# A change to a kernel

A Trainium2 kernel in raw Bass. Each change is traced through the code before it is run; then its result is given, and at the end why.

## The inputs

The reference program's inputs, by name, type and shape:

~~~text
x: float32 [32, 256, 256]
ctx_1024: float32 [32, 256, 256]
mask_BxSxS2_fk0: float32 [32, 256, 256]
L0_xattn_Wq: float32 [256, 256]
L0_xattn_bq: float32 [256]
L0_xattn_Wk: float32 [256, 256]
L0_xattn_bk: float32 [256]
L0_xattn_Wv: float32 [256, 256]
L0_xattn_bv: float32 [256]
L0_xattn_Wo: float32 [256, 256]
L0_xattn_bo: float32 [256]
L0_xattn_Wg: float32 [256, 256]
L0_xattn_bg: float32 [256]
L0_xattn_W1: float32 [1024, 256]
L0_xattn_b1: float32 [1024]
L0_xattn_W2: float32 [256, 1024]
L0_xattn_b2: float32 [256]
L0_xattn_g1: float32 [256]
L0_xattn_be1: float32 [256]
L0_xattn_g2: float32 [256]
L0_xattn_be2: float32 [256]
L1_xattn_qkv_w: float32 [768, 256]
L1_xattn_sa_out_w: float32 [256, 256]
L1_xattn_sa_out_b: float32 [256]
L1_xattn_r_w1: float32 [128, 256]
L1_xattn_r_b1: float32 [128]
L1_xattn_r_w2: float32 [1, 128]
L1_xattn_r_b2: float32 [1]
L1_xattn_ca_in_w: float32 [768, 256]
L1_xattn_ca_in_b: float32 [768]
L1_xattn_ca_out_w: float32 [256, 256]
L1_xattn_ca_out_b: float32 [256]
L1_xattn_ff_w1: float32 [1024, 256]
L1_xattn_ff_b1: float32 [1024]
L1_xattn_ff_w2: float32 [256, 1024]
L1_xattn_ff_b2: float32 [256]
L1_xattn_n1_g: float32 [256]
L1_xattn_n1_b: float32 [256]
L1_xattn_n2_g: float32 [256]
L1_xattn_n2_b: float32 [256]
L1_xattn_n3_g: float32 [256]
L1_xattn_n3_b: float32 [256]
~~~

## The kernel

This version passes the check below.

~~~python
from contextlib import ExitStack
import numpy as np
import concourse.bass as bass
from concourse import mybir
F32 = mybir.dt.float32
F32R = mybir.dt.float32r
BF16 = mybir.dt.bfloat16
FP16 = mybir.dt.float16
ACT = mybir.ActivationFunctionType
ALU = mybir.AluOpType
AX = mybir.AxisListType
P = 128
B, S, D = 32, 256, 256
H, HD = 16, 16
HH = H // 2
TT = S // P
KC = D // P
FF = 1024
NQ = FF // D
BLOCK = 64
NBLK = S // BLOCK
EPS = 1e-5
UNIT = KC * D
QSLOTS = (0, 1, 2, 0, 1, 0)
KSLOTS = (0, 0, 0, 1, 1, 2)
ROWS = len(QSLOTS) * HD
VC = 3 * HD + 1
BLOCKED = 1e30
FUTURE = 3e38
UNITS = (["q0", "k0", "v0", "o0", "g0"] + [f"up0_{i}" for i in range(NQ)] + [f"down0_{i}" for i in range(NQ)]
         + ["q1", "k1", "v1", "o1", "q2", "k2", "v2", "o2"]
         + [f"up1_{i}" for i in range(NQ)] + [f"down1_{i}" for i in range(NQ)])
U = {n: i for i, n in enumerate(UNITS)}
NORM_OF = {"q0": 0, "k0": 0, "v0": 0, "q1": 2, "k1": 2, "v1": 2, "q2": 3}
NORM_OF.update({f"up0_{i}": 1 for i in range(NQ)})
NORM_OF.update({f"up1_{i}": 4 for i in range(NQ)})
SCALE_OF = {"q0": -0.25, "q1": -0.0625, "q2": -0.25}
BIASED = [n for n in UNITS if n in NORM_OF] + ["k2", "v2"]
BCOL = {n: 2 * i for i, n in enumerate(BIASED)}
NBC = 2 * len(BIASED)
GAIN0 = NBC
SHIFT0 = GAIN0 + 2 * 5
RB1, RW2, RB2 = SHIFT0 + 10, SHIFT0 + 11, SHIFT0 + 12
NSMALL = RB2 + 1
USES = {
    0: [("tr0", 2), ("qk0", 2), ("v", 2), ("qk1", 2)],
    1: [("tro", 0), ("trc", 1), ("out", 0), ("tr1", 1)] + [(f"up{q}", 1) for q in range(NQ)]
       + [("down", 0), ("tr2", 1), ("qk0", 0), ("v", 1), ("qk1", 0)],
    2: [("tro", 2), ("out", 2), ("tr3", 2), ("v", 2), ("qk0", 2), ("qk1", 2)],
    3: [("tro", 0), ("out", 1), ("tr4", 0)] + [(f"up{q}", 0) for q in range(NQ)] + [("down", 1)],
}
NU = {k: len(v) for k, v in USES.items()}
IDX = {k: {n: i for i, (n, _) in enumerate(v)} for k, v in USES.items()}
BANK = {k: {n: b for n, b in v} for k, v in USES.items()}
TRS = {0: ["tr0"], 1: ["tro", "trc", "tr1", "tr2"], 2: ["tro", "tr3"], 3: ["tro", "tr4"]}
CHAIN = {1: 0, 3: 0, 0: 1, 2: 1}
RING = {(0, 0): 0, (0, 1): 1, (1, 0): 2, (1, 1): 0, (2, 0): 1, (2, 1): 2}
FFN_LAYER = {1: 0, 3: 1}
EXP_LAG, TURN_LAG, SPLIT_LAG, AV_LAG, OUT_LAG = 1, 2, 3, 4, 5
GROUP = 4
NG = H // GROUP
HEADS = [(0, 0), (1, -1), (2, -2)]
CHAINS = [[(3, -3), (1, 0)], [(0, 1), (2, -1)]]
BUILDS = [(0, 1), (1, 0), (2, -1)]
NORMS = [(4, -3), (1, 0), (0, 1), (2, 0), (3, -1)]
FILL = {
    0: [(1, "qk1", 1), (5, "tro", 3), (6, "out", 3), (6, "v", 2), (7, "stats4", 3), (8, "norm4", 3), (9, "tr4", 3),
        (9, "qk0", 2), (10, "up0", 3), (11, "up1", 3), (12, "down0", 3), (13, "up2", 3), (14, "down1", 3),
        (14, "qk1", 2), (15, "up3", 3)],
    1: [(0, "carryc", "c"), (1, "down2", 3), (3, "down3", 3), (5, "tro", 1), (6, "trc", 1), (6, "mask", 0),
        (7, "out", 1), (8, "stats1", 1), (9, "norm1", 1), (10, "tr1", 1), (10, "stats0", 0), (11, "up0", 1),
        (11, "norm0", 0), (12, "tr0", 0), (12, "up1", 1), (13, "down0", 1), (14, "qk0", 0), (14, "carry", 2),
        (15, "up2", 1)],
    2: [(0, "v", 0), (1, "down1", 1), (2, "qk1", 0), (3, "up3", 1), (5, "tro", 2), (5, "down2", 1), (6, "out", 2),
        (7, "down3", 1), (8, "stats2", 1), (9, "norm2", 1), (10, "tr2", 1), (10, "stats3", 2), (11, "norm3", 2),
        (12, "qk0", 1), (13, "tr3", 2), (14, "v", 1)],
}
OFFSET = {0: {1: -1, 2: -2, 3: -3}, 1: {3: -3, 1: 0, 0: 1, 2: -2, "c": -1}, 2: {0: 1, 1: 0, 2: -1}}
class Seq:
    def __init__(self, reg, off):
        self.reg, self.off = reg, off
    def __add__(self, n):
        return Seq(self.reg, self.off + n)
    def count(self, per, k):
        n = self.off * per + k
        return n if self.reg is None else self.reg * per + n
    def index(self):
        return self.off if self.reg is None else self.reg + self.off
def wait(eng, sem, value):
    if not isinstance(value, int) or value > 0:
        eng.wait_ge(sem, value)
def program(nc, x, ctx_in, mask, weights, small, rows, rw1, out):
    with ExitStack() as stack:
        def sb(name, shape, dt=F32):
            return stack.enter_context(nc.sbuf_tensor(name, shape, dt))
        def ps(name, shape):
            return stack.enter_context(nc.psum_tensor(name, shape, F32))
        made = {}
        def sem(name):
            if name not in made:
                made[name] = stack.enter_context(nc.semaphore(name))
            return made[name]
        WH = sb("WH", [P, len(UNITS) * UNIT], F32R)
        WL = sb("WL", [P, len(UNITS) * UNIT], F32R)
        QS = [sb(f"QS{r}", [ROWS, HH, S], BF16) for r in range(3)]
        KS = [sb(f"KS{r}", [ROWS, HH, S], BF16) for r in range(3)]
        X = [sb(f"X{n}", [P, TT, D]) for n in range(5)]
        ctx_tok = sb("ctx_tok", [P, TT, D])
        mask_add = [sb("mask_add0", [P, TT, S]), sb("mask_add1", [P, TT, S])]
        xhat = sb("xhat", [P, TT, D])
        XH, XL = [[sb(f"X{w}{n}", [P, KC, S], F32R) for n in range(2)] for w in "HL"]
        CH, CL = [[sb(f"C{w}{n}", [P, KC, S], F32R) for n in range(2)] for w in "HL"]
        parts = [sb(f"parts{c}", [P, 3, 2, S], BF16) for c in range(2)]
        rest = sb("rest", [P, TT, D])
        V = [sb(f"V{a}", [P, TT, H, VC], BF16) for a in range(3)]
        PR = sb("PR", [P, 4, TT, S])
        nmax = sb("nmax", [P, 4, TT])
        PH = [sb(f"PH{n}", [P, KC, TT, P], FP16) for n in range(2)]
        PL = [sb(f"PL{n}", [P, KC, TT, P], FP16) for n in range(2)]
        osum = sb("osum", [P, TT * GROUP, HD])
        orec = sb("orec", [P, TT * GROUP])
        o_tok = sb("o_tok", [P, TT, D])
        hf = sb("hf", [P, KC, S])
        hh = [sb(f"hh{n}", [P, KC, S], F32R) for n in range(2)]
        hl = [sb(f"hl{n}", [P, KC, S], F32R) for n in range(2)]
        R = sb("R", [P, 5, D])
        ident = sb("ident", [P, P])
        smalls = sb("smalls", [P, NSMALL])
        bcol = sb("bcol", [P, NBC])
        bn = sb("bn", [P, TT, 6])
        mv = sb("mv", [P, TT, 2])
        veps = sb("veps", [P, TT])
        rstd = sb("rstd", [P, TT])
        mhalf = sb("mhalf", [P, TT])
        kmean = sb("kmean", [P, KC, NBLK])
        rhid = sb("rhid", [P, NBLK])
        keep = sb("keep", [P, NBLK])
        keep_q = sb("keep_q", [P, TT])
        stage = PR
        wfull = [hf, X[3]]
        bvb = xhat
        keep_k = xhat
        router_w1 = X[4][:, 0, :].rearrange("p (c f) -> p c f", c=KC)
        router_w2 = X[4][:, 1, 0:P]
        SC = [ps(f"SC{n}", [P, TT, S]) for n in range(2)]
        PT = [ps(f"PT{n}", [P, KC, TT, P]) for n in range(2)]
        AV = ps("AV", [P, TT * GROUP, VC])
        T = [ps(f"T{n}", [P, 2, S]) for n in range(3)]
        def wait_apart(eng, *waits):
            waits = [(m, v if isinstance(v, int) else eng.to_reg(v)) for m, v in waits]
            eng.wait_ge(sem("small_loaded"), 16)
            for m, v in waits:
                wait(eng, m, v)
        def w_in(W, unit, kc, lo=0, n=D):
            at = U[unit] * UNIT + kc * D + lo
            return W[:, at:at + n]
        x_v = x.rearrange("b (t p) d -> b p t d", p=P)
        c_v = ctx_in.rearrange("b (t p) d -> b p t d", p=P)
        m_v = mask.rearrange("b (t p) d -> b p t d", p=P)
        o_v = out.rearrange("b (t p) d -> b p t d", p=P)
        def exists(seq):
            return seq.reg is not None or 0 <= seq.off < B
        def back(order, what, seq):
            at = [w for w, _ in order].index(what)
            turn = seq + -order[at][1]
            for _ in range(4 * len(order)):
                at -= 1
                if at < 0:
                    at, turn = at + len(order), turn + -1
                if exists(turn + order[at][1]):
                    return order[at][0], turn + order[at][1]
            return None
        def stream(eng, loop, attn_step, piece, shift=0):
            def turn(i):
                prev = back(HEADS, 0, i) if exists(i + -3) else None
                work = [(H * n + at + shift, name, k, i + OFFSET[a][k])
                        for n, (a, _) in enumerate(HEADS) for at, name, k in FILL[a]]
                if i.reg is None and i.off == 1:
                    work.append((5 + shift, "router", None, Seq(None, 0)))
                work.sort(key=lambda w: w[0])
                for n, (a, off) in enumerate(HEADS):
                    cur = (a, i + off) if exists(i + off) else None
                    for s in range(H):
                        attn_step(cur, prev, s)
                        for at, name, k, seq in work:
                            if at == H * n + s and exists(seq):
                                piece(name, k, seq)
                    prev = cur
            for n in range(-1, 3):
                turn(Seq(None, n))
            with loop(3, B - 1) as i:
                turn(Seq(i, 0))
            for n in range(B - 1, B + 3):
                turn(Seq(None, n))
        def head(cur, prev, s, lag):
            if s - lag >= 0:
                return None if cur is None else (*cur, s - lag)
            return None if prev is None else (*prev, H + s - lag)
        def before(a, seq, h, n):
            if h - n >= 0:
                return a, seq, h - n
            old = back(HEADS, a, seq)
            return None if old is None else (*old, H + h - n)
        def low_before(k, name, seq):
            names = {0: ["qk0", "v", "qk1"], 1: ["qk0", "v", "qk1"], 2: ["v", "qk0", "qk1"]}
            n = names[k].index(name) - 1
            if n < 0:
                old = back(BUILDS, k, seq)
                if old is None:
                    return sem("qk_low0"), 0
                (k, seq), n = old, 2
            name = names[k][n]
            if name == "v":
                return sem(f"v_low{k}"), seq.count(1, 1)
            return sem(f"qk_low{k}"), seq.count(2, int(name[2]) + 1)
        def reader_of_scores(a):
            return sem(f"exp_done{a}") if a == 2 else sem(f"min_done{a}")
        def bank_free(eng, k, name, seq):
            n, bank = IDX[k][name], BANK[k][name]
            earlier = [i for i in range(n) if USES[k][i][1] == bank]
            if earlier:
                wait(eng, sem(f"t{k}_freed"), seq.count(NU[k], earlier[-1] + 1))
            else:
                old = back(CHAINS[CHAIN[k]], k, seq)
                if old:
                    pk, pseq = old
                    last = max(i for i in range(NU[pk]) if USES[pk][i][1] == bank)
                    wait(eng, sem(f"t{pk}_freed"), pseq.count(NU[pk], last + 1))
        def mm_done(k, name, seq):
            return sem(f"t{k}_product"), seq.count(NU[k], IDX[k][name] + 1)
        def freed(k, name, seq):
            return sem(f"t{k}_freed"), seq.count(NU[k], IDX[k][name] + 1)
        def tr_high(k, name, seq):
            return sem(f"t{k}_tr_high"), seq.count(len(TRS[k]), TRS[k].index(name) + 1)
        X_OF_NORM = {0: 0, 1: 1, 2: 2, 3: 3, 4: 4}
        TR_OF_NORM = {0: (0, "tr0"), 1: (1, "tr1"), 2: (1, "tr2"), 3: (2, "tr3"), 4: (3, "tr4")}
        def x_ready(eng, n, seq):
            if n == 0:
                wait(eng, sem("x_loaded"), seq.count(16, 16))
            else:
                k, name = {1: (1, "out"), 2: (1, "down"), 3: (2, "out"), 4: (3, "out")}[n]
                wait(eng, *freed(k, name, seq))
        units = list(UNITS)
        block = stack.enter_context(nc.Block())
        @block.sync
        def _(sp):
            def sp_wait(semaphore, value):
                wait_apart(sp, (semaphore, value))
            sp.dma_start(smalls[:, :], small).then_inc(sem("small_loaded"), 16)
            sp.dma_start(R[:, :, :], rows[:, 0:5, :]).then_inc(sem("rows_loaded"), 16)
            sp.dma_start(xhat[:, 1, :], rows[:, 5, :]).then_inc(sem("bg_loaded"), 16)
            sp.dma_start(router_w1, rw1).then_inc(sem("rw1_loaded"), 16)
            for n in range(len(units)):
                if n >= 4:
                    sp.wait_ge(sem("w_split"), n - 3)
                sp.dma_start(stage[:, n % 4, :, :], weights[n].rearrange("p (a b) -> p a b", a=KC)).then_inc(
                    sem(f"w_loaded{n % 4}"), 16)
            def load_x(seq):
                sp_wait(*freed(1, "out", seq + -1))
                sp.dma_start(X[0][:, :, :], x_v[seq.index()]).then_inc(sem("x_loaded"), 16)
            def load_mask(seq):
                sp_wait(sem("min_done0"), seq.count(H, 0))
                sp.dma_start(mask_add[0][:, :, :], m_v[seq.index()]).then_inc(sem("mask_loaded"), 16)
            def load_ctx(seq):
                sp_wait(*mm_done(1, "trc", seq + -1))
                sp.dma_start(ctx_tok[:, :, :], c_v[seq.index()]).then_inc(sem("ctx_loaded"), 16)
            def stacks(a, c, seq):
                sp_wait(sem(f"qk_low{a}"), seq.count(2, c + 1))
                at = 2 * [w for w, _ in HEADS].index(a) + c
                turn = seq + -dict(HEADS)[a]
                for n in (at - 3, at - 6, at - 9):
                    old, off = HEADS[n % 6 // 2]
                    user = turn + (n // 6 + off)
                    if exists(user):
                        sp_wait(sem(f"scores_done{old}"), user.count(H, H if n % 2 else HH))
                        break
                r = RING[(a, c)]
                for slot, (pq, pk) in enumerate(zip(QSLOTS, KSLOTS)):
                    at = slice(slot * HD, (slot + 1) * HD)
                    sp.dma_start(QS[r][at, :, :], parts[c][:, pq, 0, :]).then_inc(sem(f"stack{a}_{c}"), 16)
                    sp.dma_start(KS[r][at, :, :], parts[c][:, pk, 1, :]).then_inc(sem(f"stack{a}_{c}"), 16)
            PLAN = {
                (0, 0): [("stack", 1, 0, -1)],
                (0, 8): [("stack", 1, 1, -1)],
                (1, 0): [("mask", 1), ("stack", 2, 0, -2)],
                (1, 5): [("store", -3)],
                (1, 7): [("ctx", 1)],
                (1, 8): [("x", 1), ("stack", 2, 1, -2)],
                (2, 0): [("stack", 0, 0, 1)],
                (2, 8): [("stack", 0, 1, 1)],
            }
            def step(a, s, i):
                for what, *args, off in PLAN.get((a, s), []):
                    seq = i + off
                    if not exists(seq):
                        continue
                    if what == "stack":
                        stacks(*args, seq)
                    elif what == "store":
                        sp_wait(*freed(3, "down", seq))
                        sp.dma_start(o_v[seq.index()], X[4][:, :, :]).then_inc(sem("stored"), 16)
                    else:
                        {"mask": load_mask, "ctx": load_ctx, "x": load_x}[what](seq)
            def turn(i):
                for a, _ in HEADS:
                    for s in range(H):
                        step(a, s, i)
            for n in range(-1, 3):
                turn(Seq(None, n))
            with sp.Fori(3, B - 1) as i:
                turn(Seq(i, 0))
            for n in range(B - 1, B + 3):
                turn(Seq(None, n))
            sp.wait_ge(sem("stored"), 16 * B)
        @block.gpsimd
        def _(pool):
            pool.memset(ident[:, :], 0.0).then_inc(sem("pool_zeroed"), 1)
            pool.memset(mask_add[1][:, :, :], 0.0).then_inc(sem("pool_zeroed"), 1)
            pool.memset(mhalf[:, :], -0.5).then_inc(sem("pool_zeroed"), 1)
            for a in range(3):
                pool.memset(V[a][:, :, :, 3 * HD:VC], 1.0).then_inc(sem("ones_set"), 1)
            pool.wait_ge(sem("pool_zeroed"), 3)
            pool.affine_select(out=ident[:, :], in_=ident[:, :], compare_op=ALU.not_equal, fill=1.0, base=0,
                               pattern=[[-1, P]], channel_multiplier=1).then_inc(sem("ident_ready"), 1)
            for t in range(TT):
                pool.affine_select(out=mask_add[1][:, t, :], in_=mask_add[1][:, t, :], compare_op=ALU.is_ge,
                                   fill=FUTURE, base=P * t, pattern=[[-1, S]],
                                   channel_multiplier=1).then_inc(sem("causal_ready"), 1)
            def attn_step(cur, prev, s):
                pass
            def piece(name, k, seq):
                if name == "mask":
                    wait_apart(pool, (sem("mask_loaded"), seq.count(16, 16)))
                    pool.tensor_scalar(mask_add[0][:, :, :], mask_add[0][:, :, :], 1.0, -1e9, ALU.subtract,
                                       ALU.mult).then_inc(sem("mask_made"), 1)
                elif name == "carryc":
                    wait_apart(pool, freed(1, "trc", seq), mm_done(2, "qk1", seq + -1))
                    pool.tensor_copy(CH[1][:, :, :], CH[0][:, :, :])
                    pool.tensor_copy(CL[1][:, :, :], CL[0][:, :, :]).then_inc(sem("ctx_carried"), 1)
                elif name == "carry":
                    wait(pool, sem("ln3_xhat"), seq.count(1, 1))
                    wait(pool, sem("stored"), seq.count(16, 0))
                    row = R[:, 3, :].unsqueeze(1).to_broadcast([P, TT, D])
                    pool.tensor_tensor(X[4][:, :, :], X[3][:, :, :], row, ALU.add).then_inc(sem("x_biased3"), 1)
                elif name.startswith("stats"):
                    n = int(name[5])
                    wait_apart(pool, (sem(f"ln{n}_moments"), seq.count(1, 1)))
                    pool.tensor_scalar_add(veps[:, :], mv[:, :, 1], EPS).then_inc(sem(f"ln{n}_veps"), 1)
                    wait(pool, sem(f"ln{n}_veps"), seq.count(1, 1))
                    pool.tensor_tensor(rstd[:, :], veps[:, :], mhalf[:, :], ALU.pow).then_inc(sem(f"ln{n}_rstd"), 1)
                elif name.startswith("norm"):
                    n = int(name[4])
                    if n == 3:
                        return
                    xn = X[X_OF_NORM[n]]
                    wait(pool, sem(f"ln{n}_xhat"), seq.count(1, 1))
                    row = R[:, n, :].unsqueeze(1).to_broadcast([P, TT, D])
                    pool.tensor_tensor(xn[:, :, :], xn[:, :, :], row, ALU.add).then_inc(sem(f"x_biased{n}"), 1)
                elif name in ("qk0", "qk1"):
                    c = int(name[2])
                    wait(pool, sem(f"qk_mid{k}"), seq.count(2, c + 1))
                    pool.tensor_tensor(parts[c][:, 2, :, :], rest[:, :, :], parts[c][:, 1, :, :],
                                       ALU.subtract).then_inc(sem(f"qk_low{k}"), 1)
                elif name == "v":
                    wait(pool, sem(f"v_mid{k}"), seq.count(1, 1))
                    pool.tensor_tensor(V[k][:, :, :, 2 * HD:3 * HD], rest[:, :, :].rearrange("p t (h f) -> p t h f", f=HD),
                                       V[k][:, :, :, HD:2 * HD], ALU.subtract).then_inc(sem(f"v_low{k}"), 1)
                elif name in ("up0", "up1", "up2", "up3"):
                    q = int(name[2])
                    wait(pool, sem(f"h_high{k}"), seq.count(NQ, q + 1))
                    pool.tensor_tensor(hl[q % 2][:, :, :], hf[:, :, :], hh[q % 2][:, :, :],
                                       ALU.subtract).then_inc(sem(f"h_low{k}"), 1)
            stream(pool, pool.Fori, attn_step, piece)
        @block.scalar
        def _(act):
            def attn_step(cur, prev, s):
                at = head(cur, prev, s, SPLIT_LAG)
                if at:
                    a, seq, h = at
                    wait(act, sem(f"turned{a}"), seq.count(H, h + 1))
                    old = before(a, seq, h, 2)
                    if old:
                        wait(act, sem(f"av_done{old[0]}"), old[1].count(H, old[2] + 1))
                    if a == 1:
                        act.activation(PH[h % 2][:, 0, :, :], PT[h % 2][:, 0, :, :], ACT.Copy)
                        act.activation(PH[h % 2][:, 1, 1, :], PT[h % 2][:, 1, 1, :], ACT.Copy).then_inc(
                            sem(f"p_high{a}"), 1)
                    else:
                        act.activation(PH[h % 2][:, :, :, :], PT[h % 2][:, :, :, :], ACT.Copy).then_inc(
                            sem(f"p_high{a}"), 1)
                at = head(cur, prev, s, EXP_LAG)
                if at:
                    a, seq, h = at
                    wait(act, sem(f"min_done{a}"), seq.count(H, h + 1))
                    if a == 2:
                        old = before(a, seq, h, 4)
                        if old:
                            wait(act, sem(f"turned{old[0]}"), old[1].count(H, old[2] + 1))
                    for qt in range(TT):
                        n = P if a == 1 and qt == 0 else S
                        src = SC[h % 2][:, qt, 0:n] if a == 2 else PR[:, h % 4, qt, 0:n]
                        ins = act.activation(PR[:, h % 4, qt, 0:n], src, ACT.Exp,
                                             bias=nmax[:, h % 4, qt:qt + 1], scale=-1.0)
                    ins.then_inc(sem(f"exp_done{a}"), 1)
            def piece(name, k, seq):
                if name.startswith("tr"):
                    wait(act, *mm_done(k, name, seq))
                    dst = CH[0] if name == "trc" else XH[CHAIN[k]]
                    if name == "trc":
                        wait(act, sem("ctx_carried"), seq.count(1, 0))
                    act.activation(dst[:, :, :], T[BANK[k][name]][:, :, :], ACT.Copy).then_inc(sem(f"t{k}_tr_high"), 1)
                elif name in ("qk0", "qk1"):
                    c = int(name[2])
                    wait(act, *mm_done(k, name, seq))
                    old = back(BUILDS, k, seq)
                    if old:
                        wait(act, sem(f"stack{old[0]}_{c}"), old[1].count(192, 192))
                    for side, w in enumerate("qk"):
                        b = BCOL[f"{w}{k}"] + c
                        ins = act.activation(parts[c][:, 0, side, :], T[BANK[k][name]][:, side, :], ACT.Identity,
                                             bias=bcol[:, b:b + 1])
                    ins.then_inc(sem(f"qk_high{k}"), 1)
                elif name == "v":
                    wait(act, *mm_done(k, name, seq))
                    wait(act, sem(f"av_done{k}"), seq.count(H, 0))
                    act.activation(V[k][:, :, :, 0:HD],
                                   T[BANK[k][name]][:, :, :].rearrange("p t (h f) -> p t h f", f=HD),
                                   ACT.Copy).then_inc(sem(f"v_high{k}"), 1)
                elif name in ("up0", "up1", "up2", "up3"):
                    q = int(name[2])
                    wait(act, *mm_done(k, name, seq))
                    if q:
                        wait(act, sem(f"h_low{k}"), seq.count(NQ, q))
                    else:
                        old = back(CHAINS[0], k, seq)
                        if old:
                            wait(act, sem(f"h_low{old[0]}"), old[1].count(NQ, NQ))
                    for j in range(KC):
                        b = BCOL[f"up{FFN_LAYER[k]}_{q}"] + j
                        ins = act.activation(hf[:, j, :], T[BANK[k][name]][:, j, :], ACT.Relu,
                                             bias=bcol[:, b:b + 1])
                    ins.then_inc(sem(f"t{k}_freed"), 1)
                elif name == "router":
                    act.wait_ge(sem("router_hidden"), 1)
                    act.activation(rhid[:, :], T[1][:, 0, 0:NBLK], ACT.Relu,
                                   bias=smalls[:, RB1:RB1 + 1]).then_inc(sem("router_relu"), 1)
            stream(act, act.Fori, attn_step, piece)
        @block.vector
        def _(dve):
            dve.wait_ge(sem("small_loaded"), 16)
            dve.wait_ge(sem("rows_loaded"), 16)
            dve.wait_ge(sem("bg_loaded"), 16)
            dve.tensor_tensor(R[:, 0, :], R[:, 0, :], xhat[:, 1, :], ALU.add).then_inc(sem("row0_summed"), 1)
            for n, u in enumerate(units):
                dve.wait_ge(sem(f"w_loaded{n % 4}"), 16 * (n // 4 + 1))
                st, full = stage[:, n % 4, :, :], wfull[n % 2]
                if n >= 2:
                    dve.wait_ge(sem("w_split"), n - 1)
                for kc in range(KC):
                    g = GAIN0 + 2 * NORM_OF[u] + kc if u in NORM_OF else None
                    scale = SCALE_OF.get(u, 1.0)
                    if g is None:
                        ins = dve.tensor_copy(full[:, kc, :], st[:, kc, :])
                    else:
                        ins = dve.tensor_scalar(full[:, kc, :], st[:, kc, :], smalls[:, g:g + 1], scale,
                                                ALU.mult, ALU.mult)
                ins.then_inc(sem("w_folded"), 1)
                dve.wait_ge(sem("w_folded"), n + 1)
                at = slice(n * UNIT, (n + 1) * UNIT)
                flat = full[:, :, :].rearrange("p a b -> p (a b)")
                dve.tensor_copy(WH[:, at], flat).then_inc(sem("w_high"), 1)
                if u in BCOL:
                    dve.wait_ge(sem("w_high"), n + 1)
                    c0 = BCOL[u]
                    if u in NORM_OF:
                        dve.wait_ge(sem("bias_product"), 1 + [v for v in units if v in NORM_OF].index(u))
                        dve.tensor_tensor(bcol[:, c0:c0 + 2], T[0][:, 0, c0:c0 + 2], smalls[:, c0:c0 + 2],
                                          ALU.add).then_inc(sem("bias_col"), 1)
                    else:
                        dve.tensor_copy(bcol[:, c0:c0 + 2], smalls[:, c0:c0 + 2]).then_inc(sem("bias_col"), 1)
                    nb = 1 + [v for v in units if v in BCOL].index(u)
                    if u in SCALE_OF:
                        dve.wait_ge(sem("bias_col"), nb)
                        dve.tensor_scalar_mul(bcol[:, c0:c0 + 2], bcol[:, c0:c0 + 2],
                                              SCALE_OF[u]).then_inc(sem("bias_scaled"), 1)
                    if u[0] == "v":
                        a = int(u[1])
                        dve.wait_ge(sem("bias_col"), nb)
                        if a:
                            dve.wait_ge(sem("row_product"), a)
                        else:
                            dve.wait_ge(sem("row0_summed"), 1)
                        for kc in range(KC):
                            ins = dve.tensor_copy(bvb[:, kc, 0:P], bcol[:, c0 + kc:c0 + kc + 1].to_broadcast([P, P]))
                        ins.then_inc(sem("bv_spread"), 1)
                if u[0] == "o":
                    a = int(u[1])
                    r = (0, 2, 3)[a]
                    dve.wait_ge(sem("row_product"), a + 1)
                    if a == 0:
                        dve.wait_ge(sem("row0_summed"), 1)
                    dve.tensor_tensor(R[:, r, :], T[1][:, 0, :], R[:, r, :], ALU.add).then_inc(sem("row_ready"), 1)
                dve.wait_ge(sem("w_high"), n + 1)
                dve.tensor_tensor(WL[:, at], flat, WH[:, at], ALU.subtract).then_inc(sem("w_split"), 1)
            dve.wait_ge(sem("w_split"), len(units))
            dve.wait_ge(sem("row_ready"), 3)
            dve.wait_ge(sem("bias_scaled"), 3)
            dve.wait_ge(sem("bias_col"), len(BIASED))
            dve.tensor_copy(keep[:, 0:1], smalls[:, 0:1]).then_inc(sem("start_done"), 1)
            def attn_step(cur, prev, s):
                at = head(cur, prev, s, 0)
                if at:
                    a, seq, h = at
                    scores = (sem(f"scores_done{a}"), seq.count(H, h + 1))
                    if a == 2:
                        wait(dve, *scores)
                        dve.tensor_reduce(nmax[:, h % 4, :], SC[h % 2][:, :, :], axis=AX.X,
                                          op=ALU.min).then_inc(sem("min_done2"), 1)
                    else:
                        waits = [scores]
                        old = before(a, seq, h, 4)
                        if old:
                            waits.append((sem(f"turned{old[0]}"), old[1].count(H, old[2] + 1)))
                        if h == 0:
                            waits.append((sem("mask_made"), seq.count(1, 1)) if a == 0 else
                                         (sem("sparse_ready"), TT))
                        wait_apart(dve, *waits)
                        for qt in range(TT):
                            n = P if a == 1 and qt == 0 else S
                            ins = dve.tensor_tensor_reduce(
                                out=PR[:, h % 4, qt, 0:n], in0=SC[h % 2][:, qt, 0:n],
                                in1=mask_add[a][:, qt, 0:n], scale=1.0, scalar=3.4e38, op0=ALU.add, op1=ALU.min,
                                accum_out=nmax[:, h % 4, qt:qt + 1])
                        ins.then_inc(sem(f"min_done{a}"), 1)
                out = head(cur, prev, s, OUT_LAG)
                if out and out[2] % GROUP == GROUP - 1:
                    a, seq, h = out
                    wait(dve, sem(f"av_done{a}"), seq.count(H, h + 1))
                    old = before(a, seq, h, GROUP)
                    if old:
                        wait(dve, sem(f"o_ready{old[0]}"), old[1].count(NG, old[2] // GROUP + 1))
                    dve.reciprocal(orec[:, :], AV[:, :, 3 * HD])
                    dve.tensor_reduce(osum[:, :, :], AV[:, :, 0:3 * HD].rearrange("p g (r f) -> p g f r", r=3),
                                      axis=AX.X, op=ALU.add).then_inc(sem(f"o_sum{a}"), 1)
                at = head(cur, prev, s, SPLIT_LAG)
                if at:
                    a, seq, h = at
                    wait(dve, sem(f"p_high{a}"), seq.count(H, h + 1))
                    if a == 1:
                        dve.tensor_tensor(PL[h % 2][:, 0, :, :], PT[h % 2][:, 0, :, :], PH[h % 2][:, 0, :, :],
                                          ALU.subtract)
                        dve.tensor_tensor(PL[h % 2][:, 1, 1, :], PT[h % 2][:, 1, 1, :], PH[h % 2][:, 1, 1, :],
                                          ALU.subtract).then_inc(sem(f"p_low{a}"), 1)
                    else:
                        dve.tensor_tensor(PL[h % 2][:, :, :, :], PT[h % 2][:, :, :, :], PH[h % 2][:, :, :, :],
                                          ALU.subtract).then_inc(sem(f"p_low{a}"), 1)
                if out and out[2] % GROUP == GROUP - 1:
                    a, seq, h = out
                    g = h // GROUP
                    wait(dve, sem(f"o_sum{a}"), seq.count(NG, g + 1))
                    if g == 0:
                        old = back(HEADS, a, seq)
                        if old:
                            wait(dve, *mm_done(old[0] + 1, "tro", old[1]))
                    dve.tensor_tensor(
                        o_tok[:, :, g * GROUP * HD:(g + 1) * GROUP * HD].rearrange("p t (h f) -> p t h f", f=HD),
                        osum[:, :, :].rearrange("p (t h) f -> p t h f", h=GROUP),
                        orec[:, :].rearrange("p (t h) -> p t h", h=GROUP).unsqueeze(3).to_broadcast([P, TT, GROUP, HD]),
                        ALU.mult).then_inc(sem(f"o_ready{a}"), 1)
            def piece(name, k, seq):
                if name.startswith("stats"):
                    n = int(name[5])
                    xn = X[X_OF_NORM[n]]
                    x_ready(dve, n, seq)
                    for t in range(TT):
                        ins = dve.bn_stats(bn[:, t, :], xn[:, t, :])
                    ins.then_inc(sem(f"ln{n}_stats"), 1)
                    wait_apart(dve, (sem(f"ln{n}_stats"), seq.count(1, 1)))
                    for t in range(TT):
                        ins = dve.bn_aggr(mv[:, t, :], bn[:, t, :])
                    ins.then_inc(sem(f"ln{n}_moments"), 1)
                elif name.startswith("norm"):
                    n = int(name[4])
                    xn = X[X_OF_NORM[n]]
                    wait(dve, sem(f"ln{n}_rstd"), seq.count(1, 1))
                    old = back(NORMS, n, seq)
                    if old:
                        wait(dve, *mm_done(*TR_OF_NORM[old[0]], old[1]))
                    for t in range(TT):
                        ins = dve.tensor_scalar(xhat[:, t, :], xn[:, t, :], mv[:, t, 0:1], rstd[:, t:t + 1],
                                                ALU.subtract, ALU.mult)
                    ins.then_inc(sem(f"ln{n}_xhat"), 1)
                elif name.startswith("tr"):
                    wait(dve, *tr_high(k, name, seq))
                    high, low = (CH[0], CL[0]) if name == "trc" else (XH[CHAIN[k]], XL[CHAIN[k]])
                    dve.tensor_tensor(low[:, :, :], T[BANK[k][name]][:, :, :], high[:, :, :],
                                      ALU.subtract).then_inc(sem(f"t{k}_freed"), 1)
                elif name in ("qk0", "qk1"):
                    c = int(name[2])
                    wait(dve, sem(f"qk_high{k}"), seq.count(2, c + 1))
                    wait(dve, *low_before(k, name, seq))
                    for side, w in enumerate("qk"):
                        b = BCOL[f"{w}{k}"] + c
                        ins = dve.scalar_tensor_tensor(rest[:, side, :], T[BANK[k][name]][:, side, :],
                                                       bcol[:, b:b + 1], parts[c][:, 0, side, :], ALU.add,
                                                       ALU.subtract)
                    ins.then_inc(sem(f"t{k}_freed"), 1)
                    wait(dve, *freed(k, name, seq))
                    dve.tensor_copy(parts[c][:, 1, :, :], rest[:, :, :]).then_inc(sem(f"qk_mid{k}"), 1)
                elif name == "v":
                    wait(dve, sem(f"v_high{k}"), seq.count(1, 1))
                    wait(dve, *low_before(k, name, seq))
                    dve.tensor_tensor(rest[:, :, :].rearrange("p t (h f) -> p t h f", f=HD),
                                      T[BANK[k][name]][:, :, :].rearrange("p t (h f) -> p t h f", f=HD),
                                      V[k][:, :, :, 0:HD], ALU.subtract).then_inc(sem(f"t{k}_freed"), 1)
                    wait(dve, *freed(k, name, seq))
                    dve.tensor_copy(V[k][:, :, :, HD:2 * HD],
                                    rest[:, :, :].rearrange("p t (h f) -> p t h f", f=HD)).then_inc(sem(f"v_mid{k}"), 1)
                elif name == "out":
                    n = {1: 0, 2: 2, 3: 3}[k]
                    wait(dve, *mm_done(k, name, seq))
                    wait(dve, sem(f"x_biased{n}"), seq.count(1, 1))
                    src, dst = {1: (X[0], X[1]), 2: (X[2], X[3]), 3: (X[4], X[4])}[k]
                    if k == 2:
                        wait(dve, sem("x_biased3"), seq.count(1, 0))
                    dve.tensor_tensor(dst[:, :, :], T[BANK[k][name]][:, :, :], src[:, :, :],
                                      ALU.add).then_inc(sem(f"t{k}_freed"), 1)
                elif name in ("up0", "up1", "up2", "up3"):
                    q = int(name[2])
                    wait(dve, *freed(k, name, seq))
                    if q >= 2:
                        wait(dve, sem(f"down_part{k}"), seq.count(2, q - 1))
                    dve.tensor_copy(hh[q % 2][:, :, :], hf[:, :, :]).then_inc(sem(f"h_high{k}"), 1)
                elif name == "down3":
                    n = {1: 1, 3: 4}[k]
                    wait(dve, *mm_done(k, "down", seq))
                    wait(dve, sem(f"x_biased{n}"), seq.count(1, 1))
                    src, dst = {1: (X[1], X[2]), 3: (X[4], X[4])}[k]
                    if k == 1:
                        wait(dve, *freed(2, "out", seq + -1))
                    dve.tensor_tensor(dst[:, :, :], T[BANK[k]["down"]][:, :, :], src[:, :, :],
                                      ALU.add).then_inc(sem(f"t{k}_freed"), 1)
                elif name == "router":
                    dve.tensor_copy(router_w2, smalls[:, RW2:RW2 + 1].to_broadcast([P, P])).then_inc(
                        sem("w2_spread"), 1)
                    dve.wait_ge(sem("qk_low1"), 2)
                    for c in range(KC):
                        for n in range(NBLK):
                            ins = dve.tensor_reduce(kmean[:, c, n:n + 1],
                                                    parts[c][:, :, 1, n * BLOCK:(n + 1) * BLOCK],
                                                    axis=AX.XY, op=ALU.add)
                    ins.then_inc(sem("k_sums"), 1)
                    dve.wait_ge(sem("k_sums"), 1)
                    dve.tensor_scalar_mul(kmean[:, :, :], kmean[:, :, :], 1.0 / BLOCK).then_inc(sem("k_means"), 1)
                    dve.wait_ge(sem("router_score"), 1)
                    dve.tensor_scalar(keep[:, :], T[1][:, 1, 0:NBLK], smalls[:, RB2:RB2 + 1], 0.0, ALU.add,
                                      ALU.is_gt).then_inc(sem("keep_steps"), 1)
                    dve.wait_ge(sem("keep_steps"), 1)
                    dve.wait_ge(sem("causal_ready"), TT)
                    dve.tensor_copy(keep_k[:, 0, :].rearrange("p (n t) -> p n t", t=BLOCK),
                                    keep[:, :].unsqueeze(2).to_broadcast([P, NBLK, BLOCK]))
                    for t in range(TT):
                        for half in range(2):
                            at = slice(half * BLOCK, (half + 1) * BLOCK)
                            n = 2 * t + half
                            ins = dve.tensor_copy(keep_q[at, t:t + 1], keep[at, n:n + 1])
                    ins.then_inc(sem("keep_steps"), 1)
                    dve.wait_ge(sem("keep_steps"), 2)
                    for t in range(TT):
                        dve.tensor_scalar(rest[:, t, :], keep_k[:, 0, :], keep_q[:, t:t + 1], -BLOCKED, ALU.mult,
                                          ALU.mult).then_inc(sem("keep_steps"), 1)
                        dve.wait_ge(sem("keep_steps"), 3 + 2 * t)
                        dve.tensor_scalar_add(rest[:, t, :], rest[:, t, :], BLOCKED).then_inc(sem("keep_steps"), 1)
                        dve.wait_ge(sem("keep_steps"), 4 + 2 * t)
                        dve.tensor_tensor(mask_add[1][:, t, :], mask_add[1][:, t, :], rest[:, t, :],
                                          ALU.max).then_inc(sem("sparse_ready"), 1)
            stream(dve, dve.Fori, attn_step, piece)
        @block.tensor
        def _(pe):
            pe.wait_ge(sem("small_loaded"), 16)
            for n, u in enumerate(units):
                if u in NORM_OF:
                    pe.wait_ge(sem(f"w_loaded{n % 4}"), 16 * (n // 4 + 1))
                    if n:
                        pe.wait_ge(sem("bias_col"), len([v for v in units[:n] if v in BCOL]))
                    s0 = SHIFT0 + 2 * NORM_OF[u]
                    for oc in range(KC):
                        for kc in range(KC):
                            ins = pe.matmul(T[0][:, 0, BCOL[u] + oc:BCOL[u] + oc + 1],
                                            stage[:, n % 4, kc, oc * P:(oc + 1) * P], smalls[:, s0 + kc:s0 + kc + 1],
                                            start=(kc == 0), stop=(kc == KC - 1))
                    ins.then_inc(sem("bias_product"), 1)
                if u[0] == "o":
                    pe.wait_ge(sem(f"w_loaded{n % 4}"), 16 * (n // 4 + 1))
                    pe.wait_ge(sem("bv_spread"), int(u[1]) + 1)
                    if int(u[1]):
                        pe.wait_ge(sem("row_ready"), int(u[1]))
                    for kc in range(KC):
                        ins = pe.matmul(T[1][:, 0, :], bvb[:, kc, 0:P], stage[:, n % 4, kc, :],
                                        start=(kc == 0), stop=(kc == KC - 1))
                    ins.then_inc(sem("row_product"), 1)
            pe.wait_ge(sem("start_done"), 1)
            pe.wait_ge(sem("ident_ready"), 1)
            pe.wait_ge(sem("ones_set"), 3)
            def three(out, stat, move, first, last, lone=True):
                (sh, sl), (mh, ml) = stat, move
                pe.matmul(out, sh, mh, start=first, stop=False, skip_group_check=not lone)
                pe.matmul(out, sh, ml, start=False, stop=False, skip_group_check=not lone)
                return pe.matmul(out, sl, mh, start=False, stop=last, skip_group_check=not lone)
            def features(out, unit, oc, xh, xl):
                for kc in range(KC):
                    ins = three(out, (w_in(WH, unit, kc, oc * P, P), w_in(WL, unit, kc, oc * P, P)),
                                (xh[:, kc, :], xl[:, kc, :]), kc == 0, kc == KC - 1)
                return ins
            def tokens(out, t, terms):
                for n, (unit, xh, xl) in enumerate(terms):
                    at = slice(t * P, (t + 1) * P)
                    for kc in range(KC):
                        ins = three(out, (xh[:, kc, at], xl[:, kc, at]), (w_in(WH, unit, kc), w_in(WL, unit, kc)),
                                    n == 0 and kc == 0, n == len(terms) - 1 and kc == KC - 1)
                return ins
            def attn_step(cur, prev, s):
                at = head(cur, prev, s, 0)
                if at:
                    a, seq, h = at
                    c, h8, r = h // HH, h % HH, RING[(a, h // HH)]
                    if h8 == 0:
                        wait(pe, sem(f"stack{a}_{c}"), seq.count(192, 192))
                    old = before(a, seq, h, 2)
                    if old:
                        wait(pe, reader_of_scores(old[0]), old[1].count(H, old[2] + 1))
                    for qt in range(TT):
                        n = P if a == 1 and qt == 0 else S
                        ins = pe.matmul(SC[h % 2][:, qt, 0:n], QS[r][:, h8, qt * P:(qt + 1) * P],
                                        KS[r][:, h8, 0:n], start=True, stop=True)
                    ins.then_inc(sem(f"scores_done{a}"), 1)
                at = head(cur, prev, s, TURN_LAG)
                if at:
                    a, seq, h = at
                    wait(pe, sem(f"exp_done{a}"), seq.count(H, h + 1))
                    old = before(a, seq, h, 2)
                    if old:
                        wait(pe, sem(f"p_low{old[0]}"), old[1].count(H, old[2] + 1))
                    for qt in range(TT):
                        for kc in range(1 if a == 1 and qt == 0 else KC):
                            ins = pe.transpose(PT[h % 2][:, kc, qt, :], PR[:, h % 4, qt, kc * P:(kc + 1) * P],
                                               ident[:, :])
                    ins.then_inc(sem(f"turned{a}"), 1)
                at = head(cur, prev, s, AV_LAG)
                if at:
                    a, seq, h = at
                    if h == 0:
                        wait(pe, sem(f"v_low{a}"), seq.count(1, 1))
                    if h % GROUP == 0:
                        old = before(a, seq, h, 1)
                        if old:
                            wait(pe, sem(f"o_sum{old[0]}"), old[1].count(NG, old[2] // GROUP + 1))
                    wait(pe, sem(f"p_low{a}"), seq.count(H, h + 1))
                    for qt in range(TT):
                        nk = 1 if a == 1 and qt == 0 else KC
                        for kc in range(nk):
                            for half in (PH, PL):
                                ins = pe.matmul(AV[:, qt * GROUP + h % GROUP, :], half[h % 2][:, kc, qt, :], V[a][:, kc, h, :],
                                                start=(kc == 0 and half is PH), stop=(kc == nk - 1 and half is PL))
                    ins.then_inc(sem(f"av_done{a}"), 1)
            def turn_tile(src, bank):
                for t in range(TT):
                    for kc in range(KC):
                        ins = pe.transpose(T[bank][:, kc, t * P:(t + 1) * P], src[:, t, kc * P:(kc + 1) * P],
                                           ident[:, :])
                return ins
            def piece(name, k, seq):
                if name.startswith("tr"):
                    if name == "trc":
                        wait(pe, sem("ctx_loaded"), seq.count(16, 16))
                        src = ctx_tok
                    elif name == "tro":
                        wait(pe, sem(f"o_ready{k - 1}"), seq.count(NG, NG))
                        src = o_tok
                    else:
                        wait(pe, sem(f"ln{name[2]}_xhat"), seq.count(1, 1))
                        src = xhat
                    bank_free(pe, k, name, seq)
                    turn_tile(src, BANK[k][name]).then_inc(sem(f"t{k}_product"), 1)
                elif name in ("qk0", "qk1"):
                    c = int(name[2])
                    bank_free(pe, k, name, seq)
                    wait(pe, *freed(k, TRS[k][-1], seq))
                    bank = T[BANK[k][name]]
                    xs = XH[CHAIN[k]], XL[CHAIN[k]]
                    features(bank[:, 0, :], f"q{k}", c, *xs)
                    kx = (CH[1], CL[1]) if k == 2 else xs
                    features(bank[:, 1, :], f"k{k}", c, *kx).then_inc(sem(f"t{k}_product"), 1)
                elif name == "v":
                    bank_free(pe, k, name, seq)
                    if k == 2:
                        wait(pe, sem("ctx_carried"), seq.count(1, 1))
                    kx = (CH[1], CL[1]) if k == 2 else (XH[CHAIN[k]], XL[CHAIN[k]])
                    for t in range(TT):
                        ins = tokens(T[BANK[k][name]][:, t, :], t, [(f"v{k}", *kx)])
                    ins.then_inc(sem(f"t{k}_product"), 1)
                elif name == "out":
                    bank_free(pe, k, name, seq)
                    wait(pe, *freed(k, "tro", seq))
                    terms = [(f"o{k - 1}", XH[CHAIN[k]], XL[CHAIN[k]])] + ([("g0", CH[0], CL[0])] if k == 1 else [])
                    if k == 1:
                        wait(pe, *freed(k, "trc", seq))
                    for t in range(TT):
                        ins = tokens(T[BANK[k][name]][:, t, :], t, terms)
                    ins.then_inc(sem(f"t{k}_product"), 1)
                elif name in ("up0", "up1", "up2", "up3"):
                    bank_free(pe, k, name, seq)
                    if name == "up0":
                        wait(pe, *freed(k, "tr1" if k == 1 else "tr4", seq))
                    for oc in range(KC):
                        ins = features(T[BANK[k][name]][:, oc, :], f"up{FFN_LAYER[k]}_{name[2]}", oc, XH[CHAIN[k]],
                                       XL[CHAIN[k]])
                    ins.then_inc(sem(f"t{k}_product"), 1)
                elif name.startswith("down"):
                    q = int(name[4])
                    if q == 0:
                        bank_free(pe, k, "down", seq)
                    wait(pe, sem(f"h_low{k}"), seq.count(NQ, q + 1))
                    for t in range(TT):
                        at = slice(t * P, (t + 1) * P)
                        for kc in range(KC):
                            unit = f"down{FFN_LAYER[k]}_{q}"
                            ins = three(T[BANK[k]["down"]][:, t, :], (hh[q % 2][:, kc, at], hl[q % 2][:, kc, at]),
                                        (w_in(WH, unit, kc), w_in(WL, unit, kc)),
                                        q == 0 and t == 0 and kc == 0, q == NQ - 1 and kc == KC - 1, lone=False)
                    if q < 2:
                        ins.then_inc(sem(f"down_part{k}"), 1)
                    elif q == NQ - 1:
                        ins.then_inc(sem(f"t{k}_product"), 1)
                elif name == "router":
                    pe.wait_ge(sem("rw1_loaded"), 16)
                    pe.wait_ge(sem("k_means"), 1)
                    wait(pe, *freed(1, "v", Seq(None, 0)))
                    for c in range(KC):
                        ins = pe.matmul(T[1][:, 0, 0:NBLK], router_w1[:, c, :], kmean[:, c, :], start=(c == 0),
                                        stop=(c == KC - 1))
                    ins.then_inc(sem("router_hidden"), 1)
                    pe.wait_ge(sem("router_relu"), 1)
                    pe.wait_ge(sem("w2_spread"), 1)
                    pe.matmul(T[1][:, 1, 0:NBLK], router_w2, rhid[:, :], start=True,
                              stop=True).then_inc(sem("router_score"), 1)
                    pe.wait_ge(sem("keep_steps"), 1)
            stream(pe, pe.Fori, attn_step, piece)
def kernel(**inputs):
    import numpy as _np
    import concourse.bacc as _bacc
    from concourse import mybir as _mybir
    from concourse.bass_utils import run_bass_kernel_spmd as _run
    def l0(n):
        return _np.asarray(inputs["L0_xattn_" + n])
    def l1(n):
        return _np.asarray(inputs["L1_xattn_" + n])
    def by_feature(w):
        return w.reshape(KC, HH, HD, -1).transpose(0, 2, 1, 3).reshape(D, -1)
    def unit(w):
        return w.T.reshape(KC, P, D).transpose(1, 0, 2).reshape(P, UNIT)
    def cols(v):
        return v.reshape(-1, P).T
    zero = _np.zeros(D, _np.float32)
    qkv, ca, cab = l1("qkv_w"), l1("ca_in_w"), l1("ca_in_b")
    w = {"q0": by_feature(l0("Wq")), "k0": by_feature(l0("Wk")), "v0": l0("Wv"), "o0": l0("Wo"), "g0": l0("Wg"),
         "q1": by_feature(qkv[0:D]), "k1": by_feature(qkv[D:2 * D]), "v1": qkv[2 * D:], "o1": l1("sa_out_w"),
         "q2": by_feature(ca[0:D]), "k2": by_feature(ca[D:2 * D]), "v2": ca[2 * D:], "o2": l1("ca_out_w")}
    b = {"q0": by_feature(l0("bq")), "k0": by_feature(l0("bk")), "v0": l0("bv"), "q1": zero, "k1": zero, "v1": zero,
         "q2": by_feature(cab[0:D]), "k2": by_feature(cab[D:2 * D]), "v2": cab[2 * D:]}
    for layer, (w1, b1, w2) in enumerate([(l0("W1"), l0("b1"), l0("W2")), (l1("ff_w1"), l1("ff_b1"), l1("ff_w2"))]):
        for q in range(NQ):
            at = slice(q * D, (q + 1) * D)
            w[f"up{layer}_{q}"], b[f"up{layer}_{q}"] = w1[at], b1[at]
            w[f"down{layer}_{q}"] = w2[:, at]
    norms = [(l0("g1"), l0("be1")), (l0("g2"), l0("be2")), (l1("n1_g"), l1("n1_b")), (l1("n2_g"), l1("n2_b")),
             (l1("n3_g"), l1("n3_b"))]
    small = _np.concatenate([cols(b[n]) for n in BIASED] + [cols(g) for g, _ in norms] + [cols(s) for _, s in norms]
                            + [cols(l1("r_b1")), cols(l1("r_w2")), _np.broadcast_to(l1("r_b2"), (P, 1))], axis=1)
    rows = _np.stack([l0("bo"), l0("b2"), l1("sa_out_b"), l1("ca_out_b"), l1("ff_b2"), l0("bg")])
    rw1 = by_feature(l1("r_w1").T).reshape(KC, P, P).transpose(1, 0, 2)
    arrays = {
        "x": inputs["x"], "ctx_in": inputs["ctx_1024"], "mask": inputs["mask_BxSxS2_fk0"],
        "weights": _np.stack([unit(w[n]) for n in UNITS]), "small": small,
        "rows": _np.broadcast_to(rows, (P, 6, D)), "rw1": rw1,
    }
    arrays = {n: _np.ascontiguousarray(a) for n, a in arrays.items()}
    nc = _bacc.Bacc("TRN2", target_bir_lowering=False, num_devices=1, dynamic_dma_scratch_size=1024)
    args = [nc.dram_tensor(n, a.shape, _mybir.dt.from_np(a.dtype), kind="ExternalInput").ap()
            for n, a in arrays.items()]
    out = nc.dram_tensor("out", (B, S, D), _mybir.dt.float32, kind="ExternalOutput").ap()
    program(nc, *args, out)
    r = _run(nc, [arrays], core_ids=[0])
    return r.results[0]["out"]
~~~

## The check

Each version is built for the chip and then run in the instruction-level simulator with its race detector on. The run must end, and the outputs must be finite and agree with the reference within bounds. A version can fail by a data race, a semaphore race, a deadlock, NaN or inf, wrong values, a read of memory that it has not written, or a refusal by the build. The simulator fills memory that was never written with NaN and refuses most reads of bytes that still belong to an earlier tile. The race detector takes semaphore waits and drains, with what follows from them, as order. Queue order serves between TensorE's matmuls and transposes, except in the row-tile case below; on another engine it does not order a compute instruction's write after an earlier compute instruction's read, whatever the distance. It also counts as data races, when nothing orders them, two engines on one PSUM bank and 32-partition quadrant, reads included; two matmuls from different row tiles of one tiling mode into one bank and quadrant; and two Pool instructions in which different Q7 cores both read or both write the same 16 partitions, the cores being counted from each operand's start partition. A wait on an engine's compute instruction covers its earlier compute instructions. Most reads of SBUF or PSUM bytes last written under another tensor's name are refused, padding included.

## Change 1, to the kernel above

~~~diff
--- before.py
+++ after.py
@@ -674,7 +674,7 @@
                         dve.wait_ge(sem("keep_steps"), 4 + 2 * t)
                         dve.tensor_tensor(mask_add[1][:, t, :], mask_add[1][:, t, :], rest[:, t, :],
                                           ALU.max).then_inc(sem("sparse_ready"), 1)
-            stream(dve, dve.Fori, attn_step, piece)
+            stream(dve, dve.Fori, attn_step, piece, 1)
         @block.tensor
         def _(pe):
             pe.wait_ge(sem("small_loaded"), 16)
~~~

### Trace

1. There is one hunk, a single line: the vector engine's `stream(dve, dve.Fori, attn_step, piece)` gains a fifth argument, `shift=1`. The tensor, scalar and Pool streams keep `shift=0`. No buffer, bank, semaphore, shape or operand changes; only the place of each vector `piece` among the vector `attn_step` calls moves.

2. How the shift acts. `work` holds `(H * n + at + shift, ...)` and `(5 + shift, "router", ...)`, and a piece is emitted where `at == H * n + s`, after `attn_step(cur, prev, s)`. With shift 1, a piece listed at step s is emitted on the vector queue after the attention work of step s+1. On the other three engines it still follows step s.

3. Does any piece drop off the end? A turn covers indices 0 to 47. `FILL[0]` ends at 15, giving 16; `FILL[1]` ends at 15, giving 32; `FILL[2]` ends at 14, giving 47. All are still emitted. All move by one, so the vector pieces keep their mutual order and each semaphore its increment order. Closed by `(14, "v", 1)` being the last entry of `FILL[2]`.

4. The new hazard is a cycle. Vector attention at step s+1 waits for `scores_done` of head s+1, which the tensor engine issues at its own step s+1, after its pieces of step s. So a tensor piece of step s must not need a vector piece listed at the same step s. Ordinary pieces first.

5. `norm0` at 11 is now after vector step 12, and tensor `tr0` at 12 waits `ln0_xhat`. The tensor attention of step 12 precedes `tr0` on its queue, so vector step 12 can run and then emit the norm. That closes. `trc` at 6 goes to 7, and `out` at 7 waits `freed(k, "trc", seq)`: the same one-step margin. `up0` at 10 waiting for `tr4` at 9 is the same. Tensor `down0` at 12 or 13 needs Pool `up0`, listed two steps earlier: it closes with room.

6. The router has both directions inside one piece. It is appended when `i.reg is None and i.off == 1`, at index 5 on tensor and scalar, and at index 6 on vector. On the tensor queue at step 5 it runs `pe.wait_ge(sem("k_means"), 1)`. The only increment of that semaphore is in the vector router: `dve.tensor_scalar_mul(kmean[:, :, :], ...).then_inc(sem("k_means"), 1)`. So a tensor piece needs a vector piece listed at the same step.

7. Real numbers for turn 1. `HEADS[0]` is `(0, 0)`, so `cur = (0, Seq(None, 1))`, which exists. Up to and including step 5 the tensor engine has issued scores for heads 0 to 5 of sequence 1; with sequence 0 complete, `scores_done0` reaches 16 + 6 = 22. It then enters its router piece and halts on `k_means`.

8. Vector engine: after step 5 it goes to `attn_step` of step 6, since the router index is now 6 and pieces come after attention. There `scores = (sem("scores_done0"), seq.count(H, h + 1))` is 16 + 7 = 23, waited for in `wait_apart(dve, *waits)`. The 23rd increment belongs to tensor step 6, behind the halted router piece. Neither queue can move.

9. Could anything else supply either count? `scores_done0` is incremented only by the tensor `attn_step`, and `k_means` only by the vector router. Each engine's block here is one instruction stream in written order, with each wait blocking that stream. The Trainium skill's page on debugging hangs lists an unsatisfiable set of semaphore waits among the causes of a kernel-level hang. The scalar engine also halts, on `router_hidden`, which the tensor router would have set.

10. Is an earlier stop or fault met? In turn -1 no head exists, so vector attention imposes no waits. In turn 0 only head 0 has a sequence, and the pieces emitted beside its 16 steps are those of `FILL[0]`, whose offsets -1, -2 and -3 make them non-existent. In turn 1 before step 5 only `qk1` with `k` = 1 exists, at index 1, and at 2 on vector. The tensor piece waits for `freed` of `tr2` and of `qk0`, listed at 10 and 12 of the previous turn's third block, so it proceeds. `v` of that block, listed at 14, is emitted at 47, before turn 1.

11. Races before that point? The moved instructions keep their own waits, such as `wait(dve, *mm_done(...))` and `low_before`, and the release increments move with them; later readers wait by count. Vector attention writes `PR`, `nmax`, `osum`, `orec`, `PL` and `o_tok`. The pieces emitted by then touch other buffers, so the interchange adds no unordered pair.

12. Weighing: the piece order is intact and ordinary pieces have one step to spare, but the router's handshake has none. The forecast is a certain deadlock in turn 1, with the tensor engine at its router waiting for `k_means` and the vector engine at step 6 waiting for `scores_done0` to reach 23.

Verdict before the run: it deadlocks (chance of passing: 2 in 100).

### Result

The version deadlocked.

~~~text
DeadlockException: Deadlock detected!
simulate(): machine quiescent with 7 timeline(s) still parked — deadlock:
  Core 0: PE waits for DVE, DVE waits for PE.
  The program has branches, so an instruction said to be still to come may never run.
  Core 0: PE is stuck at I-7399 (EventSemaphore, just before kernel.py:840): k_means (Sem223) is 0 and must be >= 1. DVE I-3989 (TensorScalarPtr, kernel.py:654) would add 1, but comes 15 instructions after I-3973, where DVE is stuck.
  Core 0: DVE is stuck at I-3973 (EventSemaphore, just before kernel.py:530): scores_done0 (Sem118) is 22 and must be >= 23. PE I-7408 (Matmult, kernel.py:734) would add 1, but comes 7 instructions after I-7399, where PE is stuck; 57 more instructions would add to it.
  Core 0: ACT is stuck at I-1337 (Activation, kernel.py:445): router_hidden (Sem186) is 0 and must be >= 1. PE I-7401 (Matmult, kernel.py:840) would add 1, but comes 2 instructions after I-7399, where PE is stuck.
  Core 0: PL is stuck at I-779 (TensorScalarPtr, kernel.py:334): mask_loaded (Sem110) is 32 and must be >= 48. SP I-217 (DMACopy, kernel.py:263) would add 16, but comes 13 instructions after I-203, where SP is stuck; 2 more instructions would add to it.
  Core 0: SP is stuck at I-203 (DMACopy, kernel.py:280): scores_done0 (Sem118) is 22 and must be >= 24. PE I-7408 (Matmult, kernel.py:734) would add 1, but comes 7 instructions after I-7399, where PE is stuck; 57 more instructions would add to it.
~~~

## Trying a fix

Steps 6 to 8 found it: PE parks at router wait k_means 0 of 1, behind it the increment taking scores_done0 from 22 to the 23 DVE awaits. The router is a same-step handshake, so `work.append((5 + shift, "router", None, Seq(None, 0)))` must lose its shift; the other vector pieces keep theirs.

~~~diff
--- before.py
+++ after.py
@@ -177,5 +177,5 @@
                         for n, (a, _) in enumerate(HEADS) for at, name, k in FILL[a]]
                 if i.reg is None and i.off == 1:
-                    work.append((5 + shift, "router", None, Seq(None, 0)))
+                    work.append((5, "router", None, Seq(None, 0)))
                 work.sort(key=lambda w: w[0])
                 for n, (a, off) in enumerate(HEADS):
~~~

All routers follow step 5, so vector supplies k_means before awaiting score 23. Its only preceding piece in turn 1, qk1 with k = 1, comes at vector index 2, hence qk_low1 can reach 2. Piece order is unchanged. Ordinary cross-engine needs, including tr4 to up0, trc to out and up0 to up1, are listed at least one step apart. The remaining risk is a race or a tight wait hidden behind the early stop; it looks small. Chance of passing: 90 in 100.

The patched version passed the check.

The run confirms that the unshifted router removes the cycle and that no race or wrong value shows behind it; the patched version was not run on a chip. The patch cures the fault. It gives up one part of the change, the later place of the vector router. A fixed index of 6 for the router in all streams would, by the code, also restore the match; no run tested that. The try's sentence on ordinary cross-engine needs holds for a tensor piece that needs a vector piece. Other needs do lie within one listed step, such as Pool's `qk0` waiting for `qk_mid` and the vector `qk0` waiting for `qk_high`, but they run one way.

## Why change 1 failed

The deciding rule, from the code and message, is that each engine's stream stops at an unmet wait. In a handshake that goes both ways within one piece, neither half may therefore stand behind a wait that only the partner's work after its own half can meet. Before the change the shift was 0 in all four streams, which put both halves behind the same attention step and so kept to this.

A chip would likely hang too: the Trainium skill's page on debugging hangs names unsatisfiable semaphore waits as a cause. Not run.

The trace in hindsight. The forecast was right. Step 8 decided it, and step 6 supplies the other half. Step 9's halt on `router_hidden` also appears in the message. Step 5 tests tensor-side margins only for a sample of ordinary pieces; the patched version, which keeps their shift, settles that doubt for the simulator, and likewise step 11 on races. No second fault was named.

To carry over. When one engine's share of a software-pipelined schedule is shifted, look for pieces that exchange semaphores both ways within one step, and check that no wait now placed ahead of them needs work the partner issues after its own half.
